# A change to a kernel

A Trainium2 kernel in raw Bass. Each change is traced through the code before it is run; then its result is given, and at the end why.

## The inputs

The reference program's inputs, by name, type and shape:

~~~text
x: float32 [64, 128, 256]
adj: int32 [64, 128, 128]
L0_gnn_ln1_g: float32 [256]
L0_gnn_ln1_b: float32 [256]
L0_gnn_ln2_g: float32 [256]
L0_gnn_ln2_b: float32 [256]
L0_gnn_wq: float32 [256, 256]
L0_gnn_bq: float32 [256]
L0_gnn_wk: float32 [256, 256]
L0_gnn_bk: float32 [256]
L0_gnn_wv: float32 [256, 256]
L0_gnn_bv: float32 [256]
L0_gnn_wo: float32 [256, 256]
L0_gnn_bo: float32 [256]
L0_gnn_w1: float32 [256, 1024]
L0_gnn_b1: float32 [1024]
L0_gnn_w2: float32 [1024, 256]
L0_gnn_b2: float32 [256]
L1_gnn_Wq: float32 [256, 256]
L1_gnn_Wk: float32 [256, 256]
L1_gnn_Wv: float32 [256, 256]
L1_gnn_Wo: float32 [256, 256]
L1_gnn_bo: float32 [256]
L1_gnn_gamma: float32 [256]
L1_gnn_beta: float32 [256]
~~~

## The kernel

This version passes the check below. Parts that the changes do not touch are left out, as marked.

~~~python
import concourse.bass as bass
from concourse import mybir
from contextlib import ExitStack
GRAPHS, NODES, D = 64, 128, 256
HEADS = 8
HD = D // HEADS
HIDDEN = 4 * D
PER = 4
GROUPS = GRAPHS // PER + 1
TOK = PER * NODES
KT = D // 128
HT = HIDDEN // 128
HPT = 128 // HD
WARM = 10
EPS = 1e-5
# ... lines 16 to 19 left out
ALL = slice(None)
def size(g):
    return 2 if isinstance(g, int) and g in (0, GROUPS - 1) else PER
def pairs(g):
    return range(size(g) // 2)
def graph0(g):
    return 0 if isinstance(g, int) and g == 0 else PER * g - 2
def pair0(g):
    return 0 if isinstance(g, int) and g == 0 else 2 * g - 1
def ln0(g):
    return 0 if isinstance(g, int) and g == 0 else 13 * g - 6
def ln_end(g):
    return ln0(g) + 3 * size(g) + 1
def is_last(g):
    return isinstance(g, int) and g == GROUPS - 1
def toks(g):
    return slice(0, NODES * size(g))
def of_pair(q):
    return slice(2 * q, 2 * q + 2)
def build(nc, x, adj, ln1_g, ln1_b, ln2_g, ln2_b, wq, bq, wk, bk, wv, bv, wo, bo, w1, b1, w2, b2,
# ... lines 40 to 42 left out
    def group_of(t, inner, g):
        if isinstance(g, int) and g == 0:
            return t[0:2].rearrange(f"b {inner} -> n b {inner[-1]}")
        if isinstance(g, int) and g == GROUPS - 1:
            return t[GRAPHS - 2:GRAPHS].rearrange(f"b {inner} -> n b {inner[-1]}")
        return t[2:GRAPHS - 2].rearrange(f"(g b) {inner} -> g n b {inner[-1]}", b=PER)[g - 1]
    with ExitStack() as ctx:
        def sb(name, shape, dt=f32):
            return ctx.enter_context(nc.sbuf_tensor(name, shape, dt))
        def sem(name):
            return ctx.enter_context(nc.semaphore(name))
# ... lines 54 to 58 left out
        w2_p = parts("w2", [128, HT, D])
# ... lines 60 to 71 left out
        minus_half = sb("minus_half", [128, PER])
# ... lines 73 to 94 left out
        x1_b2 = sb("x1_b2", [128, PER, D])
        n2T = parts("n2T", [128, KT, TOK])
        hT = parts("hT", [128, HT, TOK])
        x2 = sb("x2", [128, PER, D])
        x2T_f = sb("x2T_f", [128, KT, TOK])
        x2T = parts("x2T", [128, KT, TOK])
        tT = sb("tT", [128, KT, TOK])
        vo = sb("vo", [128, PER, D])
        p1 = sb("p1", [128, PER, NODES])
        p1T = sb("p1T", [128, PER, NODES])
# ... lines 105 to 111 left out
        def home(n, g):
            return (own if is_last(g) else usual)[n]
# ... lines 114 to 117 left out
        raw = {"wk": x1[:, 0:KT, :], "wq": x1[:, KT:2 * KT, :], "wv": square(pen1[:, :, :]),
               "wq1": x2[:, 0:KT, :], "wk1": x2[:, KT:2 * KT, :],
               "wv1": square(p1[:, :, :]), "wo1": square(p1T[:, :, :])}
        raw["wo"] = kT[:, :, 2 * NODES:]
        w1_raw = (flat(x2T_f[:, :, :]), flat(tT[:, :, :]))
        w2_raw = (y[:, :, :], vo[:, :, :])
        l1_T = {"wq1": x1_b2[:, 0:KT, :], "wk1": x1_b2[:, KT:2 * KT, :], "wv1": x2[:, 0:KT, :]}
        bv_cols = x1[:, KT, :].rearrange("p (t n) -> p t n", t=KT)
        lns = {n: dict(stats=sb(f"stats{n}", [128, PER, 6]), mv=sb(f"mv{n}", [128, PER, 2]),
                       ve=sb(f"ve{n}", [128, PER]), rstd=sb(f"rstd{n}", [128, PER])) for n in (1, 2, 3, 4)}
        def ln_of(n, g):
            return lns[4 if n == 3 and is_last(g) else n]
        bank = [ctx.enter_context(nc.psum_tensor(f"bank{i}", [128, 512], f32)) for i in range(8)]
        av_bank, wo_bank = 0, 1
        up_bank = (4, 5, 6, 7)
        down_bank = (4, 5)
        nx_bank, k_bank, q_bank, v_bank = (6, 7), (5, 6), (5, 4), (6, 5)
        x2_bank, t_bank, s1_bank, vo_bank = (7, 4), (7, 4), 5, (6, 7)
# ... lines 136 to 142 stand in the diff
                return own_banks["n2"]
            return (own_banks if is_last(g) else usual_banks)[n]
        w_load = {n: sem(f"{n}_load") for n in ("wk", "wq", "wv", "wo", "w1", "w2", "l1")}
        vec_load, row_load, bo_load = sem("vec_load"), sem("row_load"), sem("bo_load")
        x0_load, x_load = sem("x0_load"), sem("x_load")
        adj_load = sem("adj_load")
        out_store = sem("out_store")
        dve_half, pool_ident = sem("dve_half"), sem("pool_ident")
        pe_cols, dve_cols = sem("pe_cols"), sem("dve_cols")
        act_hi, dve_lo = sem("act_hi"), sem("dve_lo")
# ... lines 153 to 155 left out
        stand_dve, stand_pool = sem("stand_dve"), sem("stand_pool")
# ... lines 157 to 160 left out
        pe_up, pe_down = sem("pe_up"), sem("pe_down")
        pe_x2T = sem("pe_x2T")
        pe_t, pe_vo = sem("pe_t"), sem("pe_vo")
        pe_s1, pe_p1T, pe_av1 = sem("pe_s1"), sem("pe_p1T"), sem("pe_av1")
# ... lines 165 to 170 left out
        act_x2T, act_x2T_hi = sem("act_x2T"), sem("act_x2T_hi")
        act_t, act_vo = sem("act_t"), sem("act_vo")
        act_p1, act_p1T = sem("act_p1"), sem("act_p1T")
        ln_dve = {n: sem(f"ln{n}_dve") for n in (1, 2, 3)}
# ... lines 175 to 177 left out
        dve_n2T = sem("dve_n2T")
        dve_h = sem("dve_h")
        dve_x2 = sem("dve_x2")
        dve_x2T = sem("dve_x2T")
        dve_t, dve_vo = sem("dve_t"), sem("dve_vo")
# ... lines 183 to 188 stand in the diff
        pool_pen1, pool_adj_f = sem("pool_pen1"), sem("pool_adj_f")
        pool_xbo, pool_x1b, pool_x2b = sem("pool_xbo"), sem("pool_x1b"), sem("pool_x2b")
        pool_out = sem("pool_out")
# ... lines 192 to 197 stand in the diff
            def load_x(g):
                if not (isinstance(g, int) and g <= 1):
                    sp.wait_ge(ln_dve[1], ln0(g))
                    sp.wait_ge(pool_xbo, g)
                sp.dma_start(xs[:, 0:size(g), :], group_of(x, "n d", g)).then_inc(x_load, 16)
            def load_adj(g):
                sp.wait_ge(pool_bias, g)
                sp.dma_start(adj_i[:, 0:size(g), :], group_of(adj, "n k", g)).then_inc(adj_load, 16)
            def load_weight(n, dst, src):
                sp.dma_start(dst, src.rearrange("(t p) n -> p t n", p=128)).then_inc(w_load[n], 16)
            def store(g):
                sp.wait_ge(pool_out, 2 * g + 2)
                sp.dma_start(group_of(out, "n d", g), y[:, 0:size(g), :]).then_inc(out_store, 16)
            def load_row(dst, src, signal):
                sp.dma_start(dst[:, :], src.rearrange("(a d) -> a d", a=1).to_broadcast([128, D])).then_inc(signal, 16)
            sp.dma_start(x_bo[:, 0:2, :], group_of(x, "n d", 0)).then_inc(x0_load, 16)
            load_weight("wk", raw["wk"], wk)
            for n, src, k in vectors[4:]:
                sp.dma_start(vec_rows[first_col[n]:first_col[n] + k, :], src.rearrange("(t p) -> t p", p=128)).then_inc(vec_load, 16)
# ... lines 217 to 222 left out
            for t in range(KT):
                sp.dma_start(w1_raw[t], w1[128 * t:128 * t + 128]).then_inc(w_load["w1"], 16)
            for n, src in (("wq1", wq1), ("wk1", wk1), ("wv1", wv1), ("wo1", wo1)):
                sp.dma_start(raw[n], src.rearrange("(t p) n -> p t n", p=128)).then_inc(w_load["l1"], 16)
# ... lines 227 to 235 left out
            with sp.Fori(4, GROUPS - 1) as g:
                load_adj(g)
                load_x(g)
                store(g - 3)
            load_adj(GROUPS - 1)
# ... lines 241 to 252 stand in the diff
            def mm3(out, a, b, first=True, last=True):
                (a_hi, a_lo), (b_hi, b_lo) = a, b
                mm(out, a_hi, b_hi, start=first, stop=False)
                mm(out, a_hi, b_lo, start=False, stop=False)
                return mm(out, a_lo, b_hi, start=False, stop=last)
            def both(p, *index):
                return [part[index] for part in p]
            def nodes(b):
                return slice(128 * b, 128 * b + 128)
            def row(b):
                return slice(D * (b % 2), D * (b % 2) + D)
# ... lines 264 to 267 left out
            def shift_columns(dst, w, b, cols_out):
                for m in range(cols_out):
                    for t in range(KT):
                        last = mm(dst[:, m:m + 1], w(t, m), b[:, t:t + 1], start=(t == 0), stop=(t == KT - 1))
# ... lines 272 to 289 left out
            def shifts_up():
                pe.wait_ge(w_load["w1"], 32)
                shift_columns(bank[7], lambda t, m: w1_raw[t][:, nodes(m)], cols["ln2_b"], HT).then_inc(pe_shift, 1)
# ... lines 293 to 303 left out
            def l1_product(k):
# ... lines 305 to 307 left out
                else:
                    pe.wait_ge(act_l1, 2)
                    pe.wait_ge(dve_h, 6)
# ... lines 311 to 316 left out
            def norm_transpose(g):
# ... lines 318 to 320 left out
                pe.wait_ge(ln_dve[1], ln_end(g))
# ... lines 322 to 325 left out
            def project_k(g, m):
# ... lines 327 to 332 left out
                if m == 1 and not (isinstance(g, int) and g <= 1):
                    pe.wait_ge(act_v, pair0(g) + 1)
# ... lines 335 to 355 left out
            def scores(g, q):
# ... lines 357 to 359 left out
                pe.wait_ge(dve_x1, pair0(g) + q)
# ... lines 361 to 369 left out
            def p_transpose(g, q):
                for r in range(HPT):
                    pe.wait_ge(dve_p, 4 * (pair0(g) + q) + r + 1)
# ... lines 373 to 375 left out
            def attend(g, q):
                pe.wait_ge(act_pT, 2 * (pair0(g) + q) + 2)
                pe.wait_ge(dve_pT, 2 * (pair0(g) + q) + 2)
                pe.wait_ge(act_v, pair0(g) + q + 1)
# ... lines 380 to 385 left out
            def out_project(g, q):
                if isinstance(g, int) and g == 0:
                    pe.wait_ge(dve_wo, 1)
                pe.wait_ge(dve_attn, pair0(g) + q + 1)
# ... lines 390 to 394 left out
            def n2_transpose(g, P, B):
# ... lines 396 to 399 left out
                pe.wait_ge(ln_dve[2], ln_end(g))
# ... lines 401 to 404 left out
            def mlp_up(g, j, A):
                if j == 0:
                    pe.wait_ge(dve_n2T, 2 * g + 2)
                if is_last(g):
                    if j >= 4:
                        pe.wait_ge(dve_h, HT * g + j - 3)
                elif j == 0:
                    pe.wait_ge(act_p1T, g)
                elif j == 1 and A:
                    pe.wait_ge(act_v, pair0(g + 1) + size(g + 1) // 2)
                elif j == 2:
                    pe.wait_ge(dve_y, graph0(g) - 2 if not isinstance(g, int) or g > 1 else graph0(g))
                elif j == 3:
                    pe.wait_ge(dve_y, graph0(g))
                elif j >= 4:
                    pe.wait_ge(dve_h, HT * g + j - 3)
                for t in range(KT):
                    last = mm3(bank[at("up", g)[j % 4]][:, toks(g)], both(w1_p, ALL, t, nodes(j)), both(n2T, ALL, t, toks(g)),
                               t == 0, t == KT - 1)
                last.then_inc(pe_up, 1)
            def mlp_down(g, q):
                if q == 0:
                    pe.wait_ge(dve_h, HT * g + 5)
                for b in (2 * q, 2 * q + 1):
                    for j in range(HT):
                        if b == 0:
                            pe.wait_ge(dve_h, HT * g + j + 1)
# ... lines 432 to 439 stand in the diff
                    last.then_inc(pe_x2T, 1)
            def t_project(g):
                pe.wait_ge(dve_x2T, 2 * g + 2)
                for m in range(KT):
                    for t in range(KT):
                        last = mm3(bank[at("t", g)[m]][:, toks(g)], both(qk1_p, ALL, t, nodes(m)),
                                   both(home("x2T", g), ALL, t, toks(g)),
                                   t == 0, t == KT - 1)
                    last.then_inc(pe_t, 1)
            def scores1(g, P):
# ... lines 450 to 453 left out
                for b in range(size(g)):
                    for t in range(KT):
                        last = mm(bank[at("s1", g)][:, nodes(b)], home("tT", g)[:, t, nodes(b)], home("x2T_f", g)[:, t, nodes(b)],
                                  start=(t == 0), stop=(t == KT - 1))
                last.then_inc(pe_s1, 1)
            def vo_project(g, q, A):
                if isinstance(g, int) and g == 0:
                    pe.wait_ge(dve_lo, SPLIT["vo1"])
                if A:
                    pe.wait_ge(dve_n2T, 2 * g + 3 + q)
                for b in (2 * q, 2 * q + 1):
                    for t in range(KT):
                        last = mm3(bank[at("vo", g)[q]][:, row(b)], both(home("x2T", g), ALL, t, nodes(b)), both(vo1_p, ALL, t),
                                   t == 0, t == KT - 1)
                last.then_inc(pe_vo, 1)
            def p1_transpose(g):
                pe.wait_ge(act_p1, graph0(g) + size(g))
# ... lines 471 to 485 stand in the diff
                first = isinstance(gb, int) and gb == 0
                if first:
                    pe.wait_ge(dve_lo, SPLIT["w1"])
                for j in range(4):
                    if first and j == 3:
                        pe.wait_ge(dve_lo, SPLIT["qk1"])
                    mlp_up(gb, j, A)
                if A:
                    p_transpose(ga, 0)
                if B:
                    mlp_up(gb, 4, A)
                if A:
                    attend(ga, 0)
                if B:
                    mlp_up(gb, 5, A)
                if B:
                    mlp_up(gb, 6, A)
                if A:
# ... lines 504 to 533 left out
                    project_q(gp, 0)
                    project_q(gp, 1, B)
                if A:
                    n2_transpose(ga, P, B)
                if B:
# ... lines 539 to 544 stand in the diff
                    p1_transpose(gb)
                if P and size(gp) > 2:
                    if B:
# ... lines 548 to 554 stand in the diff
                p_transpose(ga, 0)
                mlp_up(gb, 4, True)
                attend(ga, 0)
                mlp_up(gb, 5, True)
                mlp_up(gb, 6, True)
                out_project(ga, 0)
                mlp_up(gb, 7, True)
                mlp_down(gb, 0)
                n2_transpose(ga, False, False)
                mlp_down(gb, 1)
                for j in range(4):
                    mlp_up(ga, j, False)
                x2_transpose(gb)
# ... lines 568 to 585 stand in the diff
            warm(3)
            norm_transpose(0)
            shifts_kq()
            pe.wait_ge(dve_nxT, 2)
            pe.wait_ge(dve_lo, SPLIT["wk"])
# ... lines 591 to 624 left out
        def _(act):
# ... lines 626 to 628 left out
            def identity(dst, src, **kw):
                return run(dst, src, ACT.Identity, **kw)
# ... lines 631 to 653 left out
            def nxT_copy(g):
                for t in range(KT):
                    act.wait_ge(pe_nxT, 2 * g + t + 1)
                    identity(nxT[0][:, t, toks(g)], bank[nx_bank[t]][:, toks(g)]).then_inc(act_nxT, 1)
            def k_copy(g, t):
                act.wait_ge(pe_k, 2 * g + t + 1)
                if t == 0:
                    act.wait_ge(pe_s, pair0(g))
                run(kT[:, t, toks(g)], bank[k_bank[t]][:, toks(g)], ACT.Identity, bias=cols["bk"][:, t:t + 1]).then_inc(act_k, 1)
            def q_copy(g, t):
                act.wait_ge(pe_q, 2 * g + t + 1)
                run(qT[:, t, toks(g)], bank[q_bank[t]][:, toks(g)], ACT.Identity, bias=cols["bq"][:, t:t + 1]).then_inc(act_q, 1)
            def v_copy(g, q):
                act.wait_ge(pe_v, pair0(g) + q + 1)
                act.wait_ge(pe_av, pair0(g) - 1 if q == 0 and not (isinstance(g, int) and g < 2) else pair0(g))
                identity(v[:, of_pair(q), :, :],
                         bank[v_bank[q]][:, :].rearrange("p (b h d) -> p b h d", b=2, h=HEADS)).then_inc(act_v, 1)
            def exps(g, q, r):
                act.wait_ge(dve_s, 4 * (pair0(g) + q) + r + 1)
                for place in range(4):
                    last = run(bank[r][:, NODES * place:NODES * place + NODES], p_s[:, r, place, :], ACT.Exp, scale=-1.0,
                               bias=neg_max[:, r, place:place + 1], accum_out=psum[:, r, place:place + 1])
                last.then_inc(act_p, 1)
            def pT_copy(g, q, r):
                act.wait_ge(pe_pT, 4 * (pair0(g) + q) + r + 1)
# ... lines 679 to 682 left out
            def attn_high(g, q):
                act.wait_ge(pe_av, pair0(g) + q + 1)
                act.wait_ge(pe_wo, pair0(g) + q)
                identity(avT[0][:, :, :], bank[av_bank][:, :].rearrange("p (h n) -> p h n", h=4)).then_inc(act_attn, 1)
            def n2T_copy(g):
                for t in range(KT):
                    act.wait_ge(pe_n2T, 2 * g + t + 1)
                    identity(n2T[0][:, t, toks(g)], bank[at("n2", g)[t]][:, toks(g)]).then_inc(act_n2T, 1)
            def gelu(g, j):
                act.wait_ge(pe_up, HT * g + j + 1)
                h = bank[at("up", g)[j % 4]][:, toks(g)]
                run(h, h, ACT.Gelu, bias=cols["b1"][:, j:j + 1]).then_inc(act_h, 1)
                act.wait_ge(act_h, HT * g + j + 1)
                act.wait_ge(pe_down, pair0(g))
                identity(hT[0][:, j, toks(g)], h).then_inc(act_h_hi, 1)
            def x2T_copy(g):
                for t in range(KT):
                    act.wait_ge(pe_x2T, 2 * g + t + 1)
                    identity(home("x2T_f", g)[:, t, toks(g)], bank[at("x2", g)[t]][:, toks(g)]).then_inc(act_x2T, 1)
            def x2T_high(g):
# ... lines 703 to 708 stand in the diff
            def exps1(g):
                act.wait_ge(dve_s1, g + 1)
                act.wait_ge(dve_r1, g)
                for b in range(size(g)):
                    p = home("p1", g)[:, b, :]
                    run(p, p, ACT.Exp, scale=-1.0, bias=neg_max1[:, b:b + 1],
                        accum_out=sum1[:, b:b + 1]).then_inc(act_p1, 1)
            def vo_copy(g, q=0):
                act.wait_ge(pe_vo, pair0(g) + q + 1)
                run(home("vo", g)[:, of_pair(q), :], bank[at("vo", g)[q]][:, :].rearrange("p (b d) -> p b d", b=2), ACT.Identity).then_inc(act_vo, 1)
            def p1T_copy(g):
                act.wait_ge(pe_p1T, g + 1)
                run(home("p1T", g)[:, 0:size(g), :], bank[at("p1", g)][:, toks(g)].rearrange("p (b n) -> p b n", b=size(g)),
                    ACT.Identity).then_inc(act_p1T, 1)
            def turn(gp, ga, gb):
                P, A, B = gp is not None, ga is not None, gb is not None
                A2 = A and size(ga) > 2
# ... lines 726 to 755 left out
                if B:
                    x2T_copy(gb)
                    x2T_high(gb)
# ... lines 759 to 762 left out
                    t_copy(gb)
                if P:
                    q_copy(gp, 0)
                    q_copy(gp, 1)
                if A:
# ... lines 768 to 778 stand in the diff
                        v_copy(gp, 1)
                    exps(gp, 0, 2)
                    exps(gp, 0, 3)
            def last_turn(ga, gb):
                run(probe[:, :], minus_half[:, 0:1], ACT.Gelu)
# ... lines 784 to 790 left out
                for j in range(5, HT):
# ... lines 792 to 795 left out
                x2T_copy(gb)
                x2T_high(gb)
                for j in range(4, HT):
                    gelu(ga, j)
                t_copy(gb)
# ... lines 801 to 808 stand in the diff
                vo_copy(ga)
                p1T_copy(ga)
            act.wait_ge(dve_half, 1)
            run(probe[:, :], minus_half[:, 0:1], ACT.Exp)
# ... lines 813 to 824 left out
            exps(0, 0, 0)
# ... lines 826 to 855 left out
        def _(dve):
            V = nc.vector
            V.memset(minus_half[:, :], -0.5).then_inc(dve_half, 1)
# ... lines 859 to 863 left out
            def shifts_kq():
                dve.wait_ge(pe_shift, 1)
                V.tensor_tensor(cols["bk"], bank[2][:, 0:KT], cols["bk"], ALU.add).then_inc(dve_shift, 1)
                V.tensor_tensor(cols["bq"], bank[2][:, KT:2 * KT], cols["bq"], ALU.add).then_inc(dve_shift, 1)
                dve.wait_ge(dve_shift, 3)
                V.tensor_scalar(cols["bq"], cols["bq"], SCALE0, None, ALU.mult).then_inc(dve_shift, 1)
            def shift_v():
                dve.wait_ge(pe_shift, 2)
                V.tensor_tensor(cols["bv"], bank[5][:, 0:KT], cols["bv"], ALU.add).then_inc(dve_shift, 1)
                dve.wait_ge(dve_shift, 5)
                dve.wait_ge(dve_lo, SPLIT["wq"])
                V.tensor_copy(bv_cols, cols["bv"][:, :, None].to_broadcast([128, KT, 128])).then_inc(dve_shift, 1)
            def shift_bo():
                dve.wait_ge(pe_shift, 3)
                dve.wait_ge(bo_load, 16)
                V.tensor_tensor(rows["bo"][:, :], bank[4][:, 0:D], rows["bo"][:, :], ALU.add).then_inc(dve_shift, 1)
            def shifts_up():
                dve.wait_ge(pe_shift, 4)
                V.tensor_tensor(cols["b1"], bank[7][:, 0:HT], cols["b1"], ALU.add).then_inc(dve_shift, 1)
# ... lines 883 to 897 left out
            def l1_copy(i, n):
                dve.wait_ge(pe_l1, 1 + i)
                V.tensor_copy(l1_T[n], bank[l1_bank[i]][:, :].rearrange("p (c d) -> p c d", c=KT)).then_inc(dve_l1, 1)
# ... lines 901 to 904 left out
            def sums(n, g, src, graphs):
                for b in graphs:
                    V.bn_stats(ln_of(n, g)["stats"][:, b, :], src[:, b, :]).then_inc(ln_dve[n], 1)
            def moments(n, g):
                t, s, k = ln_of(n, g), ln_dve[n], size(g)
                dve.wait_ge(s, ln0(g) + k)
                dve.sem_inc(stand_dve, 1)
                for b in range(k):
                    V.bn_aggr(t["mv"][:, b, :], t["stats"][:, b, :]).then_inc(s, 1)
                dve.wait_ge(s, ln0(g) + 2 * k)
                dve.wait_ge(ln_pool[n], g)
                V.tensor_scalar(t["ve"][:, 0:k], t["mv"][:, 0:k, 1], EPS, None, ALU.add).then_inc(s, 1)
            def normed(n, g, src, dst):
                t, s = ln_of(n, g), ln_dve[n]
                dve.wait_ge(ln_pool[n], g + 1)
                dve.sem_inc(stand_dve, 1)
                for b in range(size(g)):
                    V.tensor_scalar(dst[:, b, :], src[:, b, :], t["mv"][:, b, 0:1], t["rstd"][:, b:b + 1],
                                    ALU.subtract, ALU.mult).then_inc(s, 1)
# ... lines 924 to 935 left out
            def nxT_low(g):
                for t in range(KT):
                    dve.wait_ge(act_nxT, 2 * g + t + 1)
                    low(nxT[1][:, t, toks(g)], bank[nx_bank[t]][:, toks(g)], nxT[0][:, t, toks(g)]).then_inc(dve_nxT, 1)
            def biased(g, q, r):
                dve.wait_ge(pe_s, pair0(g) + q + 1)
                if q == 0 and r == 0:
                    dve.wait_ge(pool_bias, g + 1)
                dve.sem_inc(stand_dve, 1)
# ... lines 945 to 949 left out
            def divided(g, q, r):
                count = 4 * (pair0(g) + q) + r + 1
                dve.wait_ge(act_p, count)
                V.reciprocal(rsum[:, r, :], psum[:, r, :]).then_inc(dve_r, 1)
                dve.wait_ge(dve_r, count)
                V.tensor_tensor(p_s[:, r, :, :], bank[r][:, :].rearrange("p (h n) -> p h n", h=4),
                                rsum[:, r, :, None].to_broadcast([128, 4, NODES]), ALU.mult).then_inc(dve_p, 1)
            def pT_copy(g, q, r):
                dve.wait_ge(pe_pT, 4 * (pair0(g) + q) + r + 1)
                V.tensor_copy(pT[:, r, :, :], bank[r][:, :].rearrange("p (h n) -> p h n", h=4)).then_inc(dve_pT, 1)
# ... lines 960 to 962 left out
            def attn_low(g, q):
                dve.wait_ge(act_attn, pair0(g) + q + 1)
                low(avT[1][:, :, :], bank[av_bank][:, :].rearrange("p (h n) -> p h n", h=4),
                    avT[0][:, :, :]).then_inc(dve_attn, 1)
            def residual1(g, q, B):
                dve.wait_ge(pe_wo, pair0(g) + q + 1)
                if q == 0:
                    dve.wait_ge(pool_xbo, g + 1)
                    if B:
                        dve.wait_ge(pool_x1b, g)
                V.tensor_tensor(x1[:, of_pair(q), :], bank[wo_bank][:, :].rearrange("p (b d) -> p b d", b=2),
                                x_bo[:, of_pair(q), :], ALU.add).then_inc(dve_x1, 1)
            def sums2(g, q):
                dve.wait_ge(dve_x1, pair0(g) + q + 1)
                dve.sem_inc(stand_dve, 1)
# ... lines 978 to 980 left out
            def n2T_low(g):
                for t in range(KT):
                    dve.wait_ge(act_n2T, 2 * g + t + 1)
                    low(n2T[1][:, t, toks(g)], bank[at("n2", g)[t]][:, toks(g)], n2T[0][:, t, toks(g)]).then_inc(dve_n2T, 1)
# ... lines 985 to 996 stand in the diff
                for t in range(KT):
                    dve.wait_ge(act_x2T_hi, 2 * g + t + 1)
                    x_p = home("x2T", g)
                    low(x_p[1][:, t, toks(g)], bank[at("x2", g)[t]][:, toks(g)], x_p[0][:, t, toks(g)]).then_inc(dve_x2T, 1)
            def t_copy(g):
                dve.wait_ge(pe_t, 2 * g + 2)
                V.tensor_copy(home("tT", g)[:, 1, toks(g)], bank[at("t", g)[1]][:, toks(g)]).then_inc(dve_t, 1)
            def biased1(g):
                dve.wait_ge(pe_s1, g + 1)
                dve.wait_ge(pool_pen1, g + 1)
                dve.sem_inc(stand_dve, 1)
                for b in range(size(g)):
                    last = V.tensor_tensor_reduce(home("p1", g)[:, b, :], bank[at("s1", g)][:, NODES * b:NODES * b + NODES],
                                                  pen1[:, b, :], -1.0, -3.0 * MASKED, ALU.add, ALU.min, neg_max1[:, b:b + 1])
                last.then_inc(dve_s1, 1)
            def vo_copy(g, q=1):
                dve.wait_ge(pe_vo, pair0(g) + q + 1)
                V.tensor_copy(vo[:, of_pair(q), :], bank[at("vo", g)[q]][:, :].rearrange("p (b d) -> p b d", b=2)).then_inc(dve_vo, 1)
            def inverse_sums1(g):
                dve.wait_ge(act_p1, graph0(g) + size(g))
                V.reciprocal(rsum1[:, 0:size(g)], sum1[:, 0:size(g)]).then_inc(dve_r1, 1)
            def residual3(g, q):
                if q == 0:
                    dve.wait_ge(dve_r1, g + 1)
# ... lines 1021 to 1028 stand in the diff
            def sums3(g):
                dve.wait_ge(dve_y, graph0(g) + size(g))
                dve.sem_inc(stand_dve, 1)
# ... lines 1032 to 1049 stand in the diff
                P, A, B, C = gp is not None, ga is not None, gb is not None, gc is not None
                A2 = A and size(ga) > 2
                if C:
                    sums3(gc)
                if B:
                    h_low(gb, 0)
                if A:
                    pT_copy(ga, 0, 1)
                    pT_copy(ga, 0, 3)
                if C:
                    moments(3, gc)
# ... lines 1061 to 1066 left out
                if A:
# ... lines 1068 to 1142 left out
            def last_turn(ga, gb, gc):
# ... lines 1144 to 1156 left out
                moments(2, ga)
# ... lines 1158 to 1161 left out
                residual2(gb, 0)
                n2T_low(ga)
                residual2(gb, 1)
                for j in range(4):
                    h_low(ga, j)
                x2T_low(gb)
# ... lines 1168 to 1192 stand in the diff
            V.tensor_copy(vec_cols[:, :], bank[4][:, 0:COLS]).then_inc(dve_cols, 1)
            dve.wait_ge(dve_cols, 1)
            V.tensor_scalar(ln1_gs[:, :], cols["ln1_g"], SCALE0, None, ALU.mult).then_inc(dve_shift, 1)
            norm1(0)
            low_weight("wk", wk_p, cols["ln1_g"])
# ... lines 1198 to 1202 left out
            moments(1, 1)
# ... lines 1204 to 1238 left out
            with dve.Fori(3, GROUPS - 2) as g:
                turn(g + 1, g, g - 1, g - 2)
            turn(GROUPS - 1, GROUPS - 2, GROUPS - 3, GROUPS - 4)
            last_turn(GROUPS - 1, GROUPS - 2, GROUPS - 3)
        @block.gpsimd
        def _(pool):
            P = nc.gpsimd
# ... lines 1246 to 1248 left out
                            pattern=[[-1, 128]], channel_multiplier=1).then_inc(pool_ident, 1)
            def row_of(n, k):
                return rows[n][:, None, :].to_broadcast([128, k, D])
            def rstd(n, g):
                k = size(g)
# ... lines 1254 to 1259 stand in the diff
                pool.wait_ge(pool_adj_f, g)
                pool.sem_inc(stand_pool, 1)
                P.tensor_copy(adj_g[:, 0:k, :], adj_i[:, 0:k, :]).then_inc(pool_adj, 1)
                pool.wait_ge(pool_adj, g + 1)
                pool.sem_inc(stand_pool, 1)
                P.tensor_scalar(pen0[:, 0:k, :], adj_g[:, 0:k, :], 0.0, MASKED, ALU.is_le, ALU.mult).then_inc(pool_pen0, 1)
            def edges(g):
# ... lines 1267 to 1269 left out
                pool.sem_inc(stand_pool, 1)
                P.tensor_scalar(adj_s[:, 0:k, :], adj_g[:, 0:k, :], 0.1, None, ALU.mult).then_inc(pool_edge, 1)
                pool.wait_ge(pool_edge, 2 * g + 1)
                P.tensor_tensor(adj_s[:, 0:k, :], adj_s[:, 0:k, :], adj_g[:, 0:k, :], ALU.mult).then_inc(pool_edge, 1)
            def bias(g):
                k = size(g)
                pool.wait_ge(dve_s, 4 * pair0(g))
                pool.wait_ge(pool_pen0, g + 1)
                pool.wait_ge(pool_edge, 2 * g + 2)
                P.tensor_tensor(bias0[:, 0:k, :], adj_s[:, 0:k, :], pen0[:, 0:k, :], ALU.add).then_inc(pool_bias, 1)
            def mask1(g):
# ... lines 1281 to 1283 left out
                pool.sem_inc(stand_pool, 1)
                P.tensor_scalar(pen1[:, 0:k, :], adj_f[:, 0:k, :], 0.0, MASKED, ALU.is_equal, ALU.mult).then_inc(pool_pen1, 1)
            def move_up(g):
# ... lines 1287 to 1289 left out
                pool.sem_inc(stand_pool, 1)
                P.tensor_copy(adj_f[:, 0:k, :], adj_g[:, 0:k, :]).then_inc(pool_adj_f, 1)
            def first_x_plus_bo():
                pool.wait_ge(ln_dve[1], ln_end(0))
                pool.wait_ge(dve_shift, 7)
                P.tensor_tensor(x_bo[:, 0:2, :], x_bo[:, 0:2, :], row_of("bo", 2), ALU.add).then_inc(pool_xbo, 1)
            def x_plus_bo(g):
                k = size(g)
                pool.wait_ge(x_load, 16 * g)
                pool.wait_ge(dve_x1, pair0(g))
                P.tensor_tensor(x_bo[:, 0:k, :], xs[:, 0:k, :], row_of("bo", k), ALU.add).then_inc(pool_xbo, 1)
            def x1_plus_b2(g):
                k = size(g)
                pool.wait_ge(dve_x1, pair0(g) + k // 2)
# ... lines 1304 to 1306 left out
                else:
                    pool.wait_ge(dve_x2, pair0(g))
                P.tensor_tensor(x1_b2[:, 0:k, :], x1[:, 0:k, :], row_of("b2", k), ALU.add).then_inc(pool_x1b, 1)
            def x2_plus_bo(g):
                k = size(g)
                pool.wait_ge(pe_x2T, 2 * g + 2)
                x = home("x2", g)
                P.tensor_tensor(x[:, 0:k, :], x[:, 0:k, :], row_of("bo1", k), ALU.add).then_inc(pool_x2b, 1)
            def gain(g, graphs):
                pool.wait_ge(ln_dve[3], ln_end(g) - size(g) + graphs)
                o = home("y", g)
                P.tensor_tensor(o[:, 0:graphs, :], o[:, 0:graphs, :], row_of("gamma", graphs), ALU.mult).then_inc(pool_out, 1)
            def offset(g, graphs):
                pool.wait_ge(pool_out, 2 * g + 1)
                o = home("y", g)
                P.tensor_tensor(o[:, 0:graphs, :], o[:, 0:graphs, :], row_of("beta", graphs), ALU.add).then_inc(pool_out, 1)
            def turn(gp, ga, gb, gc):
                P, A, B, C = gp is not None, ga is not None, gb is not None, gc is not None
                if C:
                    rstd(3, gc)
                if P:
                    rstd(1, gp)
                    pool.wait_ge(ln_dve[1], ln_end(gp))
# ... lines 1330 to 1338 left out
                if A and B:
                    rstd(2, ga)
                    pool.wait_ge(ln_dve[2], ln_end(ga))
                if P:
                    x_plus_bo(gp)
                if A:
# ... lines 1345 to 1348 left out
            def last_turn(ga, gb, gc):
                rstd(3, gc)
                pool.wait_ge(ln_dve[3], ln_end(gc))
                gain(gc, size(gc))
                offset(gc, size(gc))
                rstd(2, ga)
                pool.wait_ge(ln_dve[2], ln_end(ga))
                x1_plus_b2(ga)
# ... lines 1357 to 1364 stand in the diff
            bias(0)
            move_up(0)
            rstd(1, 1)
            pool.wait_ge(ln_dve[1], ln_end(1))
# ... lines 1369 to 1372 left out
            rstd(2, 0)
            pool.wait_ge(ln_dve[2], ln_end(0))
# ... lines 1375 to 1380 left out
            with pool.Fori(3, GROUPS - 2) as g:
# ... lines 1382 to 1403 left out
~~~

## The check

Each version is built for the chip and then run in the instruction-level simulator with its race detector on. The run must end, and the outputs must be finite and agree with the reference within bounds. A version can fail by a data race, a semaphore race, a deadlock, NaN or inf, wrong values, a read of memory that it has not written, or a refusal by the build. The simulator fills memory that was never written with NaN and refuses most reads of bytes that still belong to an earlier tile.

## Change 1, to the kernel above

~~~diff
--- before.py
+++ after.py
@@ -136,7 +136,7 @@
         p1_bank, av1_bank, n2_bank = 4, (6, 7), (6, 7)
         usual_banks = dict(up=up_bank, down=down_bank, n2=n2_bank, x2=x2_bank, t=t_bank, s1=s1_bank, vo=vo_bank,
                            p1=p1_bank, av1=av1_bank)
-        own_banks = dict(up=(0, 1, 2, 3), down=(0,), n2=(2, 3), x2=(2, 3), t=(2, 3), s1=1, vo=(0,), p1=3, av1=(2,))
+        own_banks = dict(up=(0, 1, 2, 3), down=(0, 1), n2=(2, 3), x2=(2, 3), t=(4, 5), s1=1, vo=(0,), p1=3, av1=(2,))
         l1_bank, l1_mm_bank = (5, 4, 5), (7, 5)
         def at(n, g):
             if n == "n2" and isinstance(g, int) and g == 0:
@@ -183,6 +183,7 @@
         dve_s1, dve_r1 = sem("dve_s1"), sem("dve_r1")
         dve_y = sem("dve_y")
         dve_out = sem("dve_out")
+        end_dve, end_pool = sem("end_dve"), sem("end_pool")
         ln_pool = {n: sem(f"ln{n}_pool") for n in (1, 2, 3)}
         pool_adj, pool_pen0, pool_edge = sem("pool_adj"), sem("pool_pen0"), sem("pool_edge")
         pool_bias = sem("pool_bias")
@@ -192,6 +193,7 @@
         row_loads = [(rows["b2"], b2), (rows["bo1"], bo1), (rows["gamma"], gamma),
                      (rows["beta"], beta)]
         VECS_ALL, ROWS_ALL, L1_ALL = 16 * len(vectors), 16 * len(row_loads), 16 * 4
+        END = ((GROUPS - 2, 0), (GROUPS - 2, 1), (GROUPS - 1, 0))
         block = ctx.enter_context(nc.Block())
         @block.sync
         def _(sp):
@@ -241,12 +243,14 @@
             load_x(GROUPS - 1)
             for g in range(GROUPS - 4, GROUPS - 2):
                 store(g)
-            sp.wait_ge(dve_out, PER)
-            sp.dma_start(group_of(out, "n d", GROUPS - 2), y[:, :, :]).then_inc(out_store, 16)
+            for q in range(2):
+                sp.wait_ge(dve_out, 2 * q + 2)
+                sp.dma_start(out[graph0(GROUPS - 2) + 2 * q:graph0(GROUPS - 2) + 2 * q + 2].rearrange("b n d -> n b d"),
+                             y[:, of_pair(q), :]).then_inc(out_store, 16)
             for b in range(2):
                 sp.wait_ge(dve_out, PER + b + 1)
                 sp.dma_start(out[GRAPHS - 2 + b], home("y", GROUPS - 1)[:, b, :]).then_inc(out_store, 16)
-            sp.wait_ge(out_store, 16 * (GROUPS + 1))
+            sp.wait_ge(out_store, 16 * (GROUPS + 2))
         @block.tensor
         def _(pe):
             mm, tr = nc.tensor.matmul, nc.tensor.transpose
@@ -432,8 +436,18 @@
                         last = mm3(bank[at("down", g)[q]][:, row(b)], both(hT, ALL, j, nodes(b)), both(w2_p, ALL, j),
                                    j == 0, j == HT - 1)
                 last.then_inc(pe_down, 1)
+            def last_down(g, b, tiles):
+                if b == 0 and tiles[0] == 0:
+                    pe.wait_ge(dve_h, HT * g + 5)
+                for j in tiles:
+                    if b == 0:
+                        pe.wait_ge(dve_h, HT * g + j + 1)
+                    last = mm3(bank[at("down", g)[b]][:, row(0)], both(hT, ALL, j, nodes(b)), both(w2_p, ALL, j),
+                               j == 0, j == HT - 1)
+                if tiles[-1] == HT - 1:
+                    last.then_inc(pe_down, 1)
             def x2_transpose(g):
-                pe.wait_ge(dve_x2, pair0(g) + size(g) // 2)
+                pe.wait_ge(dve_x2, pair0(g) + (size(g) if is_last(g) else size(g) // 2))
                 for t in range(KT):
                     for b in range(size(g)):
                         last = tr(bank[at("x2", g)[t]][:, nodes(b)], home("x2", g)[:, b, 128 * t:128 * t + 128], ident[:, :])
@@ -471,15 +485,21 @@
                 for b in range(size(g)):
                     last = tr(bank[at("p1", g)][:, nodes(b)], home("p1", g)[:, b, :], ident[:, :])
                 last.then_inc(pe_p1T, 1)
-            def attend1(g):
-                pe.wait_ge(act_p1T, g + 1)
+            def attend1(g, q):
+                if q == 0:
+                    pe.wait_ge(act_p1T, g + 1)
+                for b in (2 * q, 2 * q + 1):
+                    last = mm(bank[at("av1", g)[q]][:, row(b)], home("p1T", g)[:, b, :], home("vo", g)[:, b, :], start=True, stop=True)
+                    if is_last(g):
+                        last.then_inc(pe_av1, 1)
+                if not is_last(g):
+                    last.then_inc(pe_av1, 1)
+            def attend1_pairs(g):
                 pe.wait_ge(act_vo, g + 1)
                 if size(g) > 2:
                     pe.wait_ge(dve_vo, g)
                 for q in pairs(g):
-                    for b in (2 * q, 2 * q + 1):
-                        last = mm(bank[at("av1", g)[q]][:, row(b)], home("p1T", g)[:, b, :], home("vo", g)[:, b, :], start=True, stop=True)
-                    last.then_inc(pe_av1, 1)
+                    attend1(g, q)
             def turn(gp, ga, gb):
                 P, A, B = gp is not None, ga is not None, gb is not None
                 A2 = A and size(ga) > 2
@@ -539,6 +559,15 @@
                     scores1(gb, P)
                 if P:
                     scores(gp, 0)
+                if is_last(gp):
+                    vo_project(gb, 0, A)
+                    p1_transpose(gb)
+                    vo_project(gb, 1, A)
+                    pe.wait_ge(act_vo, gb + 1)
+                    attend1(gb, 0)
+                    pe.wait_ge(dve_vo, gb)
+                    attend1(gb, 1)
+                    return
                 if B:
                     for q in pairs(gb):
                         vo_project(gb, q, A)
@@ -548,7 +577,7 @@
                         pe.wait_ge(dve_s1, gb + 1)
                     project_v(gp, 1)
                 if B:
-                    attend1(gb)
+                    attend1_pairs(gb)
             def last_turn(ga, gb):
                 for j in range(4):
                     mlp_up(gb, j, True)
@@ -568,18 +597,24 @@
                 for j in range(4, HT):
                     mlp_up(ga, j, False)
                 t_project(gb)
+                vo_project(gb, 0, False)
                 scores1(gb, False)
-                vo_project(gb, 0, False)
-                mlp_down(ga, 0)
+                last_down(ga, 0, range(0, HT))
+                last_down(ga, 1, range(0, 2))
                 p1_transpose(gb)
+                last_down(ga, 1, range(2, HT))
+                pe.wait_ge(dve_vo, gb)
+                attend1(gb, 0)
                 x2_transpose(ga)
                 vo_project(gb, 1, False)
                 t_project(ga)
-                attend1(gb)
+                pe.wait_ge(act_vo, gb + 1)
+                attend1(gb, 1)
                 scores1(ga, False)
                 vo_project(ga, 0, False)
                 p1_transpose(ga)
-                attend1(ga)
+                pe.wait_ge(act_vo, ga + 1)
+                attend1(ga, 0)
             pe.wait_ge(pool_ident, 2)
             warm(WARM)
             vector_columns()
@@ -703,6 +738,13 @@
                 for t in range(KT):
                     act.wait_ge(act_x2T, 2 * g + t + 1)
                     identity(home("x2T", g)[0][:, t, toks(g)], home("x2T_f", g)[:, t, toks(g)]).then_inc(act_x2T_hi, 1)
+            def last_x2T(g):
+                for t in range(KT):
+                    act.wait_ge(pe_x2T, 2 * g + t + 1)
+                    identity(home("x2T", g)[0][:, t, toks(g)], bank[at("x2", g)[t]][:, toks(g)]).then_inc(act_x2T_hi, 1)
+                for t in range(KT):
+                    act.wait_ge(dve_x2T, 2 * g + t + 1)
+                    identity(home("x2T_f", g)[:, t, toks(g)], bank[at("x2", g)[t]][:, toks(g)]).then_inc(act_x2T, 1)
             def t_copy(g):
                 act.wait_ge(pe_t, 2 * g + 1)
                 run(home("tT", g)[:, 0, toks(g)], bank[at("t", g)[0]][:, toks(g)], ACT.Identity).then_inc(act_t, 1)
@@ -768,11 +810,13 @@
                     n2T_copy(ga)
                 if B:
                     exps1(gb)
-                if P:
+                if P and not is_last(gp):
                     exps(gp, 0, 0)
                 if B:
                     vo_copy(gb)
                     p1T_copy(gb)
+                if is_last(gp):
+                    exps(gp, 0, 0)
                 if P:
                     exps(gp, 0, 1)
                     if size(gp) > 2:
@@ -801,8 +845,7 @@
                 run(probe[:, :], minus_half[:, 0:1], ACT.Exp)
                 exps1(gb)
                 p1T_copy(gb)
-                x2T_copy(ga)
-                x2T_high(ga)
+                last_x2T(ga)
                 vo_copy(gb, 1)
                 t_copy(ga)
                 exps1(ga)
@@ -985,12 +1028,16 @@
             def h_low(g, j):
                 dve.wait_ge(act_h_hi, HT * g + j + 1)
                 low(hT[1][:, j, toks(g)], bank[at("up", g)[j % 4]][:, toks(g)], hT[0][:, j, toks(g)]).then_inc(dve_h, 1)
+            def last_residual2(g, b):
+                dve.wait_ge(pe_down, pair0(g) + b + 1)
+                if b == 0:
+                    dve.wait_ge(pool_x1b, g + 1)
+                V.tensor_tensor(home("x2", g)[:, b, :], bank[at("down", g)[b]][:, 0:D], x1_b2[:, b, :], ALU.add).then_inc(dve_x2, 1)
             def residual2(g, q):
                 dve.wait_ge(pe_down, pair0(g) + q + 1)
                 if q == 0:
                     dve.wait_ge(pool_x1b, g + 1)
-                    if not is_last(g):
-                        dve.wait_ge(dve_y, graph0(g))
+                    dve.wait_ge(dve_y, graph0(g))
                 V.tensor_tensor(home("x2", g)[:, of_pair(q), :], bank[at("down", g)[q]][:, :].rearrange("p (b d) -> p b d", b=2),
                                 x1_b2[:, of_pair(q), :], ALU.add).then_inc(dve_x2, 1)
             def x2T_low(g):
@@ -1021,8 +1068,11 @@
                     dve.wait_ge(pool_x2b, g + 1)
                     if not is_last(g):
                         dve.wait_ge(out_store, 16 * g)
-                dve.wait_ge(pe_av1, pair0(g) + q + 1)
+                if not is_last(g):
+                    dve.wait_ge(pe_av1, pair0(g) + q + 1)
                 for b in (2 * q, 2 * q + 1):
+                    if is_last(g):
+                        dve.wait_ge(pe_av1, pair0(g) + b + 1)
                     V.scalar_tensor_tensor(out=home("y", g)[:, b, :], in0=bank[at("av1", g)[q]][:, D * (b % 2):D * (b % 2) + D],
                                            scalar=rsum1[:, b:b + 1], in1=home("x2", g)[:, b, :],
                                            op0=ALU.mult, op1=ALU.add).then_inc(dve_y, 1)
@@ -1032,18 +1082,35 @@
                 sums(3, g, home("y", g), range(size(g)))
             def norm3(g):
                 normed(3, g, home("y", g), home("y", g))
-            def gained3(g):
+            def end_sums(u):
+                g, q = END[u]
+                dve.wait_ge(dve_y, graph0(g) + 2 * q + 2)
+                dve.sem_inc(stand_dve, 1)
+                for b in (2 * q, 2 * q + 1):
+                    V.bn_stats(ln_of(3, g)["stats"][:, b, :], home("y", g)[:, b, :]).then_inc(end_dve, 1)
+            def end_moments(u):
+                g, q = END[u]
+                t = ln_of(3, g)
+                dve.wait_ge(end_dve, 7 * u + 2)
+                dve.wait_ge(ln_pool[3], GROUPS - 2)
+                dve.sem_inc(stand_dve, 1)
+                for b in (2 * q, 2 * q + 1):
+                    V.bn_aggr(t["mv"][:, b, :], t["stats"][:, b, :]).then_inc(end_dve, 1)
+                dve.wait_ge(end_dve, 7 * u + 4)
+                V.tensor_scalar(t["ve"][:, of_pair(q)], t["mv"][:, of_pair(q), 1], EPS, None, ALU.add).then_inc(end_dve, 1)
+            def end_gained(u):
+                g, q = END[u]
                 o, t = home("y", g), ln_of(3, g)
-                dve.wait_ge(ln_dve[3], ln0(g) + 2 * size(g))
                 dve.wait_ge(row_load, ROWS_ALL)
-                for b in range(size(g)):
+                for b in (2 * q, 2 * q + 1):
                     V.scalar_tensor_tensor(out=o[:, b, :], in0=o[:, b, :], scalar=t["mv"][:, b, 0:1], in1=rows["gamma"][:, :],
-                                           op0=ALU.subtract, op1=ALU.mult).then_inc(ln_dve[3], 1)
-            def shifted3(g):
+                                           op0=ALU.subtract, op1=ALU.mult).then_inc(end_dve, 1)
+            def end_shifted(u):
+                g, q = END[u]
                 o, t = home("y", g), ln_of(3, g)
-                dve.wait_ge(ln_pool[3], g + 1)
-                dve.wait_ge(ln_dve[3], ln_end(g))
-                for b in range(size(g)):
+                dve.wait_ge(end_pool, u + 1)
+                dve.wait_ge(end_dve, 7 * u + 7)
+                for b in (2 * q, 2 * q + 1):
                     V.scalar_tensor_tensor(out=o[:, b, :], in0=o[:, b, :], scalar=t["rstd"][:, b:b + 1], in1=rows["beta"][:, :],
                                            op0=ALU.mult, op1=ALU.add).then_inc(dve_out, 1)
             def turn(gp, ga, gb, gc):
@@ -1168,25 +1235,30 @@
                 for j in range(4, HT):
                     h_low(ga, j)
                 t_copy(gb)
+                vo_copy(gb, 0)
                 biased1(gb)
-                vo_copy(gb, 0)
                 inverse_sums1(gb)
-                residual2(ga, 0)
+                last_residual2(ga, 0)
+                last_residual2(ga, 1)
+                residual3(gb, 0)
                 x2T_low(ga)
+                end_sums(0)
+                end_moments(0)
+                end_gained(0)
                 t_copy(ga)
-                for q in pairs(gb):
-                    residual3(gb, q)
+                residual3(gb, 1)
+                end_shifted(0)
                 biased1(ga)
-                sums3(gb)
+                end_sums(1)
+                end_moments(1)
                 inverse_sums1(ga)
-                moments(3, gb)
-                gained3(gb)
+                end_gained(1)
+                end_shifted(1)
                 residual3(ga, 0)
-                sums3(ga)
-                moments(3, ga)
-                gained3(ga)
-                shifted3(gb)
-                shifted3(ga)
+                end_sums(2)
+                end_moments(2)
+                end_gained(2)
+                end_shifted(2)
             sums1(0)
             moments(1, 0)
             dve.wait_ge(pe_cols, 1)
@@ -1254,6 +1326,11 @@
                 pool.wait_ge(ln_dve[n], ln0(g) + 2 * k + 1)
                 t = ln_of(n, g)
                 P.tensor_tensor(t["rstd"][:, 0:k], t["ve"][:, 0:k], minus_half[:, 0:k], ALU.pow).then_inc(ln_pool[n], 1)
+            def end_rstd(u):
+                g, q = END[u]
+                t = ln_of(3, g)
+                pool.wait_ge(end_dve, 7 * u + 5)
+                P.tensor_tensor(t["rstd"][:, of_pair(q)], t["ve"][:, of_pair(q)], minus_half[:, of_pair(q)], ALU.pow).then_inc(end_pool, 1)
             def adjacency(g):
                 k = size(g)
                 pool.wait_ge(adj_load, 16 * g + 16)
@@ -1357,8 +1434,8 @@
                 x2_plus_bo(gb)
                 mask1(ga)
                 x2_plus_bo(ga)
-                rstd(3, gb)
-                rstd(3, ga)
+                for u in range(len(END)):
+                    end_rstd(u)
             rstd(1, 0)
             adjacency(0)
             edges(0)
~~~

### Trace

**Step 1. Hunks in order.** Constants: GROUPS=17. Group 15 has size 4, graph0=58, pair0=29. Group 16 has size 2, graph0=62, pair0=31.
- `own_banks`: down becomes (0, 1), t becomes (4, 5); av1 stays (2,), vo (0,), s1 1, p1 3.
- New semaphores `end_dve`, `end_pool`; `END` = (15,0), (15,1), (16,0).
- SP: group 15 is stored in two halves; final `out_store` count is 16*19.
- PE: `last_down`; `x2_transpose` wait for the last group; `attend1` split by pair, with one `pe_av1` increment per graph for the last group; an `is_last(gp)` branch in `turn`; `last_turn` reordered.
- ACT: `last_x2T`; `exps(gp, 0, 0)` moved in the turn with gp=16.
- DVE: `last_residual2`; `residual2` and `residual3` waits; the `end_*` helpers; reordered `last_turn`.
- Pool: `end_rstd` replaces two `rstd(3, ...)`.

**Step 2. Stores.** Group stores 0..14 make 15. Then come two halves and two graphs: 19, equal to GROUPS+2. `end_shifted` raises `dve_out` to 2, 4, 6. SP waits for 2, 4, 5, 6, and the slices start at 58 and 60. `residual3(15,0)` waits for `out_store` 240, and store 15 cannot contribute early because it waits for `dve_out`. The counts close.

**Step 3. end_dve arithmetic.** Each unit adds 2 (stats), 2 (aggr), 1 (ve), 2 (gained) = 7. For u=1, the stats reach 9 and the wait is 7+2=9. Aggr reaches 11 against 7+4, ve reaches 12 against Pool's 7+5, gained reaches 14 against 7+7. `end_gained` reads `mv`, whose two writes were waited for at 7u+4 just before `ve`. `end_pool` reaches u+1. `ln_pool[3]` 15 is met by rstd(3,0..14). Operands are [128,256] slices in SBUF with [128,1] scalars, the form used before. Nothing is left open here.

**Step 4. last_down.** Do the up products in banks 0..3 collide with down in banks 0 and 1? For b=0, `pe.wait_ge(dve_h, HT * g + 5)` covers tile 4, which sat in bank 0. By the end of b=0 all eight `dve_h` waits are met, so bank 1 (tile 5) is free before b=1. The b=1 group pauses after tiles 0 and 1, while `p1_transpose(15)` writes bank 4. A `first_mm` clears bits only in its own bank, so bank 1 keeps its sums. `pe_down` goes 31 to 32, 33, and `last_residual2` waits for exactly those. Each graph has its own bank, so reading bank 0 while PE writes bank 1 is clean. `x2_transpose` waits for `dve_x2` 31+2=33.

**Step 5. Banks after that in last_turn.**
- `vo_project(15,0)` uses bank 6, whose last tile, j=6, was covered by the down waits.
- `attend1(15,0)` reuses bank 6 after `pe.wait_ge(dve_vo, gb)`: 14 copies for groups 1..14 plus the new one give 15.
- `t_project(16)` uses banks 4 and 5. Bank 4 was read by `p1T_copy(15)`, covered by `act_p1T` in `attend1(15,0)`. Bank 5 was read by `biased1(15)`, which precedes `exps1` and so `p1T_copy`.
- `scores1(16)` in bank 1 and `vo_project(16,0)` in bank 0 follow the `dve_x2` 33 wait.
- `attend1(15,1)` in bank 7 waits for `act_vo` 16, the copy out of bank 7.

**Step 6. last_x2T.** Could ACT and DVE read one bank together? ACT takes bank 2 then 3 and signals `act_x2T_hi`; DVE's `x2T_low` reads bank t after hi t. The second ACT pass waits for `dve_x2T` 2g+t+1, so ACT returns to bank t after DVE has left it. `t_project` needs only the split parts. `scores1` needs `x2T_f`; its waits are left out. ACT runs `t_copy(16)` after both copies in a strict FIFO, so a wait on `act_t` would cover it, but the line is unseen.

**Step 7. Is there a cycle in last_turn?** DVE: biased1(15), inverse sums, last_residual2 ×2, residual3(15,0), x2T_low(16). PE: p1_transpose(15), rest of down, attend1(15,0), x2_transpose(16), vo_project(15,1), t_project(16). The PE wait `dve_x2` 33 comes after `attend1(15,0)` on PE and before `residual3` on DVE, so neither blocks. ACT reaches `vo_copy(15,1)` after `last_x2T`, whose DVE half does not need it. `end_shifted(0)` needs Pool past `x2_plus_bo(16)`, which needs `pe_x2T` 34, already reachable. No cycle in the printed lines.

**Step 8. The turn with gp=16.** PE runs vo_project(14,0), p1_transpose, vo_project(14,1), then waits for `act_vo` 15 and `dve_vo` 14. ACT runs exps1, vo_copy, p1T_copy, exps(16,0,0). `p1T_copy` needs only `act_p1` through PE, and no later DVE work. `is_last(None)` is False. Some of DVE's turn is left out, but no printed line gives a cycle.

**Step 9. attend1 for the last group.** In `attend1(ga, 0)` with ga=16 the loop is:
`last = mm(bank[at("av1", g)[q]][:, row(b)], ...)` and `if is_last(g): last.then_inc(pe_av1, 1)`.
`at("av1", 16)[0]` is bank 2 for both graphs: b=0 writes columns 0:256, b=1 writes 256:512. `pe_av1` goes 31 to 32 after b=0, then 33 after b=1. Nothing stands between the two matmuls on PE.

DVE in `residual3(16,0)`: at b=0 `dve.wait_ge(pe_av1, pair0(g) + b + 1)` waits for 32, then `scalar_tensor_tensor` reads `bank[2][:, 0:256]`. Does anything order that read against the b=1 matmul? The wait at 33 stands only before DVE's second instruction. The waits at q==0, `dve_r1` 17 and `pool_x2b` 17, concern earlier work, and `act_p1`, behind `dve_r1`, precedes the p1 transpose. PE has no wait between b=0 and b=1 either. So DVE may read bank 2 while PE writes bank 2, in all four quadrants.

The columns are disjoint, so would that be harmless? The Trainium skill's PSUM page says a TensorE write and a VectorE read on one bank × quadrant collide even on disjoint columns, raise `PSUM_COLLISION`, and can return wrong data; its rule is to guard by bank, not address. Before the change the single increment followed both matmuls, which closed this.

**Step 10. Same pattern elsewhere?** For group 15, `attend1` increments once per pair, and pairs use banks 6 and 7, so `residual3(15,0)` on bank 6 meets `attend1(15,1)` only on bank 7. Down was given two banks. Only the last group's av1 splits its signal within one bank.

**Step 11. Weighing.** Counts, stores and the deadlock search close on the printed lines. The one open fault is bank 2: the read released by `pe_av1` 32 is unordered with the b=1 matmul. DVE may arrive late in some timing, but no semaphore enforces that. The forecast is a PSUM bank conflict reported as a data race. Some doubt remains over whether the detector counts an unordered pair or only a real overlap.

Verdict before the run: it fails with a data race (chance of passing: 14 in 100).

### Result

The version failed with a data race.

~~~text
PsumBankConflict: PSUM bank conflict (core 0): DVE READ(bank2) and the earlier PE WRITE(bank2) both use PSUM bank 2, partitions 0-31, and nothing orders them: the earlier instruction is PE instruction #6356 and engine DVE is only synchronized with PE instructions through #6355.
Prior Instruction I-2690 :  PE Matmult out=[dt.float32@bank2_set+256:[[512, 128], [1, 256]]] in=[dt.float32@x_bo_set+256:[[1024, 128], [1, 256]], dt.float32@bias0_set+128:[[512, 128], [1, 128]]] start_tensor_calc=True stop_tensor_calc=True tile_size=(128, 128) tile_position=(0, 0)  update:S[pe_av1]++1
Current Instruction I-4899 : DVE TensorScalarPtr wait:S[pe_av1]>=32 out=[dt.float32@xs_set+512:[[1024, 128], [1, 256]]] in=[dt.float32@bank2_set:[[512, 128], [1, 256]], dt.float32@rsum1_set:[[4, 128], [1, 1]], dt.float32@xs_set:[[1024, 128], [1, 256]]] op0=AluOpType.mult reverse0=False op1=AluOpType.add reverse1=False apply_transpose=False is_tensor_scalar_addr=False is_scalar_tensor_tensor=True is_tensor_tensor_scan=False negate_second_output=False  update:S[dve_y]++1
~~~

## Trying a fix

Step 9 found it: PE #6356, I-2690, is graph 1's matmul into bank2+256, while I-4899 waits only for pe_av1>=32, hence #6355. One bank per graph keeps the split signal; bank 3 is free, since attend1 waits for act_p1T behind its copy-out.

~~~diff
--- before.py
+++ after.py
@@ -137,5 +137,5 @@
         usual_banks = dict(up=up_bank, down=down_bank, n2=n2_bank, x2=x2_bank, t=t_bank, s1=s1_bank, vo=vo_bank,
                            p1=p1_bank, av1=av1_bank)
-        own_banks = dict(up=(0, 1, 2, 3), down=(0, 1), n2=(2, 3), x2=(2, 3), t=(4, 5), s1=1, vo=(0,), p1=3, av1=(2,))
+        own_banks = dict(up=(0, 1, 2, 3), down=(0, 1), n2=(2, 3), x2=(2, 3), t=(4, 5), s1=1, vo=(0,), p1=3, av1=(2, 3))
         l1_bank, l1_mm_bank = (5, 4, 5), (7, 5)
         def at(n, g):
@@ -490,5 +490,5 @@
                     pe.wait_ge(act_p1T, g + 1)
                 for b in (2 * q, 2 * q + 1):
-                    last = mm(bank[at("av1", g)[q]][:, row(b)], home("p1T", g)[:, b, :], home("vo", g)[:, b, :], start=True, stop=True)
+                    last = mm(bank[at("av1", g)[b if is_last(g) else q]][:, row(b)], home("p1T", g)[:, b, :], home("vo", g)[:, b, :], start=True, stop=True)
                     if is_last(g):
                         last.then_inc(pe_av1, 1)
@@ -1074,5 +1074,5 @@
                     if is_last(g):
                         dve.wait_ge(pe_av1, pair0(g) + b + 1)
-                    V.scalar_tensor_tensor(out=home("y", g)[:, b, :], in0=bank[at("av1", g)[q]][:, D * (b % 2):D * (b % 2) + D],
+                    V.scalar_tensor_tensor(out=home("y", g)[:, b, :], in0=bank[at("av1", g)[b if is_last(g) else q]][:, D * (b % 2):D * (b % 2) + D],
                                            scalar=rsum1[:, b:b + 1], in1=home("x2", g)[:, b, :],
                                            op0=ALU.mult, op1=ALU.add).then_inc(dve_y, 1)
~~~

Graph 0 stays in bank 2 and graph 1 moves to bank 3 for both writer and reader, so the read released at 32 no longer shares a bank with the next matmul. Bank 3's earlier reader, p1T_copy(16), is covered by act_p1T 17, and no count changes. The remaining risk is a second fault behind the first, in left-out waits such as those of scores1 or in the reordered turn; the printed lines show none. Chance of passing: 87 in 100.

The patched version passed the check.

The run confirms that one bank per graph removes the conflict and that no second fault shows in the check; the patched version was not run on a chip. The patch cures the fault: writer and reader both move graph 1 to bank 3, and no wait is added. It gives up no part of the change and takes only the use of bank 3 at that point. No other printed place needs the same repair.

## Why change 1 failed

The deciding rule is the one on the Trainium skill's PSUM page: a TensorE write and a VectorE read on one bank × quadrant collide even on disjoint columns. A chip can raise the error and return wrong data when they overlap (not run here). Before the change, the single `pe_av1` increment after both matmuls protected these reads.

The trace in hindsight. Step 9 decided it, and its finding holds. Step 6 left the `x2T_f` wait of `scores1` open, and step 8 passed over DVE lines of the turn that are left out; step 7 was limited to printed lines. The result settles step 11's doubt: the detector objects to an unordered pair on one bank. The pass of the patched version, which keeps the rest of the change, shows that these left-out lines cause no failure in the check. It settles nothing about the chip.

To carry over. When one semaphore increment after several matmuls is split into one per matmul, check whether any matmul after an early signal, with nothing ordering it against the released VectorE or ScalarE read, writes the same PSUM bank and quadrant as that read; disjoint columns do not separate them.
